# A change to a kernel

A Trainium2 kernel in raw Bass. Each change is traced through the code before it is run; then its result is given, and at the end why.

## The inputs

From the reference program:

~~~python
kernel_name = 'mk_gnn_preln_d4_gnn_r8_2d5fc3'
~~~

The reference program's inputs, by name, type and shape:

~~~text
x: float32 [6250, 64]
src: int32 [200000]
dst: int32 [200000]
edge_attr_32: float32 [200000, 32]
L0_gnn_W1: float32 [64, 64]
L0_gnn_b1: float32 [64]
L0_gnn_W2: float32 [64, 64]
L0_gnn_b2: float32 [64]
L1_gnn_We_k: float32 [64, 1, 64]
L1_gnn_We_b: float32 [1, 64]
L1_gnn_Ws_k: float32 [64, 64]
L1_gnn_Ws_b: float32 [64]
L1_gnn_Wr_k: float32 [64, 1, 64]
L1_gnn_Wr_b: float32 [1, 64]
L1_gnn_Wa_k: float32 [64, 1]
L1_gnn_Wa_b: float32 [1]
L2_gnn_w_self1: float32 [64, 64]
L2_gnn_b_self1: float32 [64]
L2_gnn_w_s2d1: float32 [64, 64]
L2_gnn_b_s2d1: float32 [64]
L2_gnn_w_d2s1: float32 [64, 64]
L2_gnn_b_d2s1: float32 [64]
L2_gnn_w_self2: float32 [64, 64]
L2_gnn_b_self2: float32 [64]
L2_gnn_w_s2d2: float32 [64, 64]
L2_gnn_b_s2d2: float32 [64]
L2_gnn_w_d2s2: float32 [64, 64]
L2_gnn_b_d2s2: float32 [64]
L3_gnn_W1n: float32 [64, 128]
L3_gnn_b1n: float32 [128]
L3_gnn_W2n: float32 [128, 64]
L3_gnn_b2n: float32 [64]
L3_gnn_W1e: float32 [32, 64]
L3_gnn_b1e: float32 [64]
L3_gnn_W2e: float32 [64, 64]
L3_gnn_b2e: float32 [64]
L3_gnn_res_w: float32 [1]
L3_gnn_dp_scale: float32 [1]
L3_gnn_gamma: float32 [64]
L3_gnn_beta: float32 [64]
~~~

## The kernel

This version passes the check below. Parts that the changes do not touch are left out, as marked.

~~~python
from contextlib import ExitStack
import concourse.bass as bass
from concourse import mybir
ALU = mybir.AluOpType
ACT = mybir.ActivationFunctionType
AX_X = mybir.AxisListType.X
F32 = mybir.dt.float32
BF16 = mybir.dt.bfloat16
I32 = mybir.dt.int32
P = 128
N_NODES, D, E_EDGES, DE = 6250, 64, 200000, 32
NT = 49
NP = NT * P
# ... lines 14 to 20 stand in the diff
EP = G * GE
T = G * GT
GH = G // 2
SHIFT = 13
PITCH = 1 << SHIFT
TAG = 0x40000000
LESS = 2048.0
EPS = 1e-5
BIG = 1e30
assert NP >= N_NODES and G % 2 == 0 and GE + NP <= PITCH and LESS > GE
class Steps:
    def __init__(self, eng, sem, base=0, turn=0, per=0):
        self.eng, self.sem, self.base, self.turn, self.per, self.n = eng, sem, base, turn, per, 0
    def did(self, instruction, by=1):
        instruction.then_inc(self.sem, by)
        self.n += by
    def wait(self):
        self.eng.wait_ge(self.sem, self.turn * self.per + self.base + self.n)
    def link(self, instruction):
        self.did(instruction)
        self.wait()
def prefetch_row(dram, row, width):
    return dram.rearrange("(a n) -> a n", a=1)[:, bass.ds(row, width)].to_broadcast([P, width])
def build_program(nc, a, out, dbg):
    top = ExitStack()
    passing = {"scope": ExitStack(), "numbers": []}
    def sem(name, keep=False):
        if keep:
            return top.enter_context(nc.semaphore(name))
        handle = passing["scope"].enter_context(nc.semaphore(name))
        passing["numbers"].append(handle)
        return handle
    def end_phase():
# ... lines 54 to 78 left out
    def keep(name, shape, dt):
        return top.enter_context(nc.sbuf_tensor(name, shape, dt))
    x_sb = keep("x_sb", [P, NT, D], F32)
    y_sb = keep("y_sb", [P, NT, D], F32)
    h_sb = keep("h_sb", [P, NT, D], F32)
    t_sb = keep("t_sb", [P, NT, D], F32)
    h3 = keep("h3", [P, NT, 3 * D], BF16)
# ... lines 86 to 100 left out
    with ExitStack() as c:
        def sb(name, shape, dt):
            return c.enter_context(nc.sbuf_tensor(name, shape, dt))
# ... lines 104 to 113 left out
        with nc.Block() as block:
# ... lines 115 to 135 left out
            def _(act):
                act.wait_ge(vs, 1)
                with act.Fori(0, NT) as i:
                    act.dma_start(adj_rows[bass.ds(i * P, P), 0:NP], zero_b[:]).then_inc(zr, 16)
# ... lines 140 to 162 left out
    with ExitStack() as c:
        def sb(name, shape, dt):
            return c.enter_context(nc.sbuf_tensor(name, shape, dt))
# ... lines 166 to 169 left out
        earlier = sb("earlier", [P, 2 * GE - P], F32)
# ... lines 171 to 181 left out
        with nc.Block() as block:
# ... lines 183 to 206 left out
            def _(dve):
# ... lines 208 to 214 left out
                def turn(i, first):
                    t = Steps(dve, vs1, turn=i, per=5 * 2)
                    for b in range(2):
                        dve.wait_ge(rows[b], i * 16 + 16)
                        for k in range(GT):
                            col = bass.ds((i * 2 + b) * GT + k, 1)
                            w = earlier[:, GE - P - k * P:2 * GE - P - k * P]
                            last = nc.vector.scalar_tensor_tensor(
                                out=junk[:, k, :], in0=key_row[:, b, :].bitcast(F32), scalar=key_c[:, col].bitcast(F32),
                                in1=w, op0=ALU.is_equal, op1=ALU.mult, accum_out=tally[:, b, k:k + 1])
# ... lines 225 to 229 left out
                        t.link(nc.vector.tensor_scalar(slot[:, b, :], key_c[:, bass.ds((i * 2 + b) * GT, GT)], TAG - 1, None,
# ... lines 231 to 239 left out
            def _(pool):
# ... lines 241 to 245 left out
                def turn(i, first):
                    for b in range(2):
# ... lines 248 to 252 left out
                        for k in range(GT):
                            nc.gpsimd.indirect_dma_start(
                                adj_d, bass.IndirectOffsetOnAxis(ap=slot[:, b, k:k + 1], axis=0),
# ... lines 256 to 263 left out
    with ExitStack() as c:
        def sb(name, shape, dt):
            return c.enter_context(nc.sbuf_tensor(name, shape, dt))
        R_IN = 3
        blk = sb("blk", [P, R_IN, NB, BW], BF16)
        blkT = sb("blkT", [P, R_IN, NB, BW], BF16)
        in_part = sb("in_part", [P, NT, NBLK], F32)
        out_part = sb("out_part", [P, NT, NBLK], F32)
        psT = [c.enter_context(nc.psum_tensor(f"psT{j}", [P, BW], BF16)) for j in range(NB)]
# ... lines 273 to 278 left out
        with nc.Block() as block:
            @block.sync
            def _(sp):
                def turn(i, first):
                    for C in range(NBLK):
                        if not (first and C < R_IN):
                            sp.wait_ge(turned, before(C, i) * NB)
                            sp.wait_ge(summed, before(C, i))
                        sp.dma_start(blk[:, C % R_IN], adj_rows[bass.ds(i * BW, BW), C * BW:(C + 1) * BW]
# ... lines 288 to 292 left out
            def _(pe):
                def turn(i, first):
                    for C in range(NBLK):
                        pe.wait_ge(loaded[C % R_IN], i * (16 * uses[C % R_IN]) + 16 * (C // R_IN + 1))
                        for j in range(NB):
                            if not (first and C == 0):
                                pe.wait_ge(moved, i * (NBLK * NB) + ((C - 1) * NB + j + 1))
                            for t in range(NB):
                                mm = nc.tensor.transpose(psT[j][:, t * P:(t + 1) * P],
                                                         blk[:, C % R_IN, t, j * P:(j + 1) * P], identb[:])
                            mm.then_inc(turned, 1)
# ... lines 304 to 307 left out
            def _(act):
                def turn(i, first):
                    for C in range(NBLK):
# ... lines 311 to 313 left out
                        for j in range(NB):
                            act.wait_ge(turned, i * (NBLK * NB) + (C * NB + j + 1))
                            nc.scalar.activation(blkT[:, C % R_IN, j, :], psT[j][:], ACT.Copy,
                                                 accum_out=out_part[:, C * NB + j, bass.ds(i, 1)]).then_inc(moved, 1)
                        act.wait_ge(moved, i * (NBLK * NB) + ((C + 1) * NB))
                        act.dma_start(adjT_d[C * BW:(C + 1) * BW, bass.ds(i * BW, BW)].rearrange("(t p) s -> p t s", p=P),
# ... lines 320 to 326 left out
            def _(dve):
                with dve.Fori(0, NBLK) as i:
                    for C in range(NBLK):
                        dve.wait_ge(loaded[C % R_IN], i * (16 * uses[C % R_IN]) + 16 * (C // R_IN + 1))
                        nc.vector.tensor_reduce(in_part[:, bass.ds(i * NB, NB), C], blk[:, C % R_IN], AX_X,
                                                ALU.add).then_inc(summed, 1)
                dve.wait_ge(summed, NBLK * NBLK)
                dve.wait_ge(moved, NBLK * NBLK * NB)
# ... lines 335 to 337 left out
    with ExitStack() as c:
        def sb(name, shape, dt):
            return c.enter_context(nc.sbuf_tensor(name, shape, dt))
# ... lines 341 to 352 left out
        low = sb("low", [P, NT], F32)
        alive = sb("alive", [P, NT], F32)
        ps_in = c.enter_context(nc.psum_tensor("ps_in", [P, NT], F32))
        ps_tot = c.enter_context(nc.psum_tensor("ps_tot", [P, NT], F32))
        vs, pl, mm_s, rooted = sem("n_dve"), sem("n_pool"), sem("n_pe"), sem("n_root")
        with nc.Block() as block:
# ... lines 359 to 376 left out
            def _(dve):
# ... lines 378 to 390 left out
                s.link(nc.vector.tensor_tensor_scan(cum_t[:], ones[:, 0:NT], tot[:], 0.0, ALU.mult, ALU.add))
# ... lines 392 to 406 left out
                s.link(nc.vector.tensor_scalar(low[:], ei[:, 1, :], float(P - 1), None, ALU.not_equal))
                s.link(nc.vector.tensor_scalar(alive[:], deg_in[:], 0.0, None, ALU.is_gt))
                s.link(nc.vector.tensor_mul(own_end[:], low[:], alive[:]))
# ... lines 410 to 413 left out
    def each(row):
        return row.unsqueeze(2).to_broadcast([P, NT, D])
    def along(vector):
        return vector.unsqueeze(1).to_broadcast([P, NT, D])
    def row_of(name, width=D):
        return a[name].rearrange("(a n) -> a n", a=1).to_broadcast([P, width])
    def split(s):
        for part in range(3):
            src = h_sb if part == 0 else t_sb
            s.link(nc.vector.tensor_copy(h3[:, :, part * D:(part + 1) * D], src[:]))
            if part < 2:
                s.link(nc.vector.tensor_sub(t_sb[:], src[:], h3[:, :, part * D:(part + 1) * D]))
    def norm_phase(tag, scale, with_split):
        with ExitStack() as c:
            mean = c.enter_context(nc.sbuf_tensor(f"mean{tag}", [P, NT], F32))
            var = c.enter_context(nc.sbuf_tensor(f"var{tag}", [P, NT], F32))
            std = c.enter_context(nc.sbuf_tensor(f"std{tag}", [P, NT], F32))
            rstd = c.enter_context(nc.sbuf_tensor(f"rstd{tag}", [P, NT], F32))
            vs, rooted = sem(f"ln_dve{tag}"), sem(f"ln_root{tag}")
            with nc.Block() as block:
                @block.scalar
                def _(act):
                    act.wait_ge(vs, 6)
                    nc.scalar.sqrt(std[:], var[:]).then_inc(rooted, 1)
                @block.vector
                def _(dve):
                    s = Steps(dve, vs)
                    s.link(nc.vector.tensor_reduce(mean[:], x_sb[:], AX_X, ALU.add))
                    s.link(nc.vector.tensor_scalar_mul(mean[:], mean[:], 1.0 / D))
                    s.link(nc.vector.tensor_sub(h_sb[:], x_sb[:], each(mean[:])))
                    s.link(nc.vector.tensor_mul(t_sb[:], h_sb[:], h_sb[:]))
                    s.link(nc.vector.tensor_reduce(var[:], t_sb[:], AX_X, ALU.add))
                    s.link(nc.vector.tensor_scalar(var[:], var[:], 1.0 / D, EPS, ALU.mult, ALU.add))
                    dve.wait_ge(rooted, 1)
                    s.link(nc.vector.reciprocal(rstd[:], std[:]))
                    if scale is not None:
                        s.link(nc.vector.tensor_mul(rstd[:], rstd[:], scale[:]))
                    s.link(nc.vector.tensor_scalar_max(h_sb[:], h_sb[:], 0.0))
                    s.link(nc.vector.tensor_mul(h_sb[:], h_sb[:], each(rstd[:])))
                    if with_split:
                        split(s)
        end_phase()
    sw_load = [sem(f"s_load{q}", keep=True) for q in range(4)]
    sw_used, sw_high, sw_low, sw_made, sw_taken, sw_w, sw_chain = (
        sem(n, keep=True) for n in ("s_used", "s_high", "s_low", "s_made", "s_taken", "s_weights", "s_chain"))
    sweeps = [0]
    def sweep(matrix, weight, scale, accumulate):
        n = sweeps[0]
        sweeps[0] += 1
        RING = 4
        uses = [len(range(q, NBLK, RING)) for q in range(RING)]
# ... lines 465 to 479 stand in the diff
            with nc.Block() as block:
                @block.sync
                def _(sp):
                    sp.dma_start(w2[0:D, :], a[weight]).then_inc(sw_w, 16)
                    sp.dma_start(w2[D:P, :], a[weight]).then_inc(sw_w, 16)
                    def turn(i, first):
                        for kb in range(NBLK):
                            if not (first and kb < RING):
                                sp.wait_ge(sw_used, before(kb, i))
                            sp.dma_start(ring[:, kb % RING], matrix[kb * BW:(kb + 1) * BW, bass.ds(i * BW, BW)]
                                         .rearrange("(t p) s -> p t s", p=P)).then_inc(sw_load[kb % RING], 16)
                    turn(0, True)
                    with sp.Fori(1, NBLK) as i:
                        turn(i, False)
                @block.tensor
                def _(pe):
                    pe.wait_ge(sw_w, 32 * (n + 1))
                    with pe.Fori(0, NBLK) as i:
                        pe.wait_ge(sw_high, i + (tb + 1))
                        pe.wait_ge(sw_low, i + (tb + 1))
                        for kb in range(NBLK):
                            q = kb % RING
# ... lines 502 to 521 stand in the diff
                    if n == 0:
# ... lines 523 to 529 stand in the diff
                        dve.sem_inc(sw_high, 1)
# ... lines 531 to 537 stand in the diff
                        if accumulate:
                            nc.vector.tensor_mul(tmp[:], ps_y[:], sc).then_inc(sw_taken, 1)
                            dve.wait_ge(sw_taken, i + (tb + 2))
                            nc.vector.tensor_add(y_sb[:, nodes, :], y_sb[:, nodes, :], tmp[:]).then_inc(sw_chain, 1)
                        else:
                            nc.vector.tensor_mul(y_sb[:, nodes, :], ps_y[:], sc).then_inc(sw_taken, 1)
    def bias_phase(tag, biases, factors, work):
        with ExitStack() as c:
            rows = c.enter_context(nc.sbuf_tensor(f"rows{tag}", [P, len(biases), D], F32))
            ld, vs = sem(f"bias_load{tag}"), sem(f"bias_dve{tag}")
            with nc.Block() as block:
                @block.sync
                def _(sp):
                    for r, name in enumerate(biases):
                        sp.dma_start(rows[:, r, :], row_of(name)).then_inc(ld, 16)
                @block.vector
                def _(dve):
                    dve.wait_ge(ld, 16 * len(biases))
                    work(Steps(dve, vs), rows)
        end_phase()
    norm_phase("0", norm_out, True)
    sweep(adjT_d, "L0_gnn_W1", norm_in, False)
    def between(s, rows):
        s.link(nc.vector.tensor_add(h_sb[:], y_sb[:], along(rows[:, 0, :])))
        s.link(nc.vector.tensor_scalar_max(h_sb[:], h_sb[:], 0.0))
        s.link(nc.vector.tensor_mul(h_sb[:], h_sb[:], each(norm_out[:])))
        split(s)
    bias_phase("0a", ["L0_gnn_b1"], None, between)
    sweep(adjT_d, "L0_gnn_W2", norm_in, False)
    def close0(s, rows):
        s.link(nc.vector.tensor_add(x_sb[:], x_sb[:], y_sb[:]))
        s.link(nc.vector.tensor_add(x_sb[:], x_sb[:], along(rows[:, 0, :])))
    bias_phase("0b", ["L0_gnn_b2"], None, close0)
    if dbg and dbg["stop"] == "L0":
        return finish_debug(nc, top, sem, dbg, {"x": x_sb[:]})
    def node_product(tag, width, fill, local=(), stores=(), hidden=False, prepare=None, extra_bias=None, factor=None):
        per_bank = min(NB, 512 // width)
        banks = -(-NB // per_bank)
        with ExitStack() as c:
            def sb(name, shape, dt=F32):
                return c.enter_context(nc.sbuf_tensor(name + tag, shape, dt))
            wid = P if hidden else width
            wcat = sb("wcat", [D + 1, wid])
            hst = sb("hst", [P, NB, D])
            hT = sb("hT", [D + 1, BW])
            stage = sb("stage", [P, NB, width])
            ps_x = c.enter_context(nc.psum_tensor("ps_x" + tag, [D, 2, 512], F32))
            ps_m = c.enter_context(nc.psum_tensor("ps_m" + tag, [P, banks, 512], F32))
            if hidden:
# ... lines 587 to 594 stand in the diff
            hid_made, hid_out, hid_act, prep, chain = (
                sem(f"{n}{tag}") for n in ("np_hid", "np_hidout", "np_hidact", "np_prep", "np_chain"))
            extra = prepare(c) if prepare else None
            loads = [0]
            with nc.Block() as block:
                @block.sync
                def _(sp):
                    loads[0] = 16 * fill(sp, wcat, wl, extra)
                    if hidden:
                        sp.dma_start(w2n[:], a["L3_gnn_W2n"]).then_inc(wl, 16)
                        sp.dma_start(b2n[:], row_of("L3_gnn_b2n")).then_inc(wl, 16)
                        sp.dma_start(dps[:], row_of("L3_gnn_dp_scale", 1)).then_inc(wl, 16)
                        loads[0] += 48
                    def turn(i):
                        sp.wait_ge(taken, i + 1)
                        for cols, rows in stores:
                            sp.dma_start(rows[bass.ds(i * BW, BW), :].rearrange("(t p) d -> p t d", p=P),
                                         stage[:, :, cols]).then_inc(stored, 16)
                    if stores:
                        with sp.Fori(0, NBLK) as i:
                            turn(i)
                        sp.wait_ge(stored, 16 * len(stores) * NBLK)
                @block.tensor
                def _(pe):
                    pe.wait_ge(wl, loads[0])
                    if extra is not None:
                        extra["pe"](pe, prep)
                    def turn(i, first):
                        pe.wait_ge(copied, i + 1)
                        pe.nop(nofuse=True)
                        for j in range(NB):
                            tr = nc.tensor.transpose(ps_x[:, j // 4, (j % 4) * P:(j % 4 + 1) * P], hst[:, j, :], ident[:])
                        tr.then_inc(turned, 1)
                        pe.wait_ge(moved, i * 2 + 2)
# ... lines 629 to 644 stand in the diff
                        mm.then_inc(made, 1)
                    turn(0, True)
                    with pe.Fori(1, NBLK) as i:
                        turn(i, False)
                @block.scalar
                def _(act):
                    def turn(i, first):
                        act.wait_ge(turned, i + 1)
                        if not first:
                            act.wait_ge(made, i)
                        nc.scalar.copy(hT[0:D, 0:512], ps_x[:, 0, :]).then_inc(moved, 1)
# ... lines 656 to 662 stand in the diff
                @block.vector
                def _(dve):
                    nc.vector.memset(hT[D:D + 1, :], 1.0).then_inc(prep, 1)
                    if extra is not None:
                        extra["dve"](dve, prep, wl, loads[0])
                    else:
                        dve.sem_inc(prep, 1)
                    dve.wait_ge(wl, loads[0])
                    def turn(i, first):
                        nodes = bass.ds(i * NB, NB)
                        if not first:
# ... lines 674 to 682 stand in the diff
                        ct = Steps(dve, chain, turn=i, per=banks + (2 if hidden else 0))
                        for b in range(banks):
                            w = min(per_bank, NB - b * per_bank)
                            ct.did(nc.vector.tensor_copy(
                                stage[:, b * per_bank:b * per_bank + w, :],
                                ps_m[:, b, 0:w * width].rearrange("p (j f) -> p j f", j=w)))
                        ct.wait()
                        if hidden:
                            ct.link(nc.vector.tensor_add(stage[:], stage[:], b2n[:].unsqueeze(1).to_broadcast([P, NB, D])))
                            ct.link(nc.vector.tensor_scalar(stage[:], stage[:], dps[:, 0:1], None, ALU.mult))
                        for cols, keep_in in local:
                            nc.vector.tensor_copy(keep_in[:, nodes, :], stage[:, :, cols]).then_inc(sw_chain, 1)
                        dve.nop(nofuse=True)
                        dve.sem_inc(taken, 1)
                    turn(0, True)
                    with dve.Fori(1, NBLK) as i:
                        turn(i, False)
        end_phase()
    def dst_rows(g):
        return dstf_d[1:EP + 1].rearrange("(a n) -> a n", a=1)[:, bass.ds(g * GE, GE)].to_broadcast([P, GE])
    def part_rows(table, g):
        return table[bass.ds(g * GE, GE), :].rearrange("(p k) d -> p (k d)", p=P)
    def collect(tag, finish):
        with ExitStack() as c:
            def sb(name, shape, dt=F32):
                return c.enter_context(nc.sbuf_tensor(name + tag, shape, dt))
            last_row = sb("last_row", [P, 2, GT * D])
            iota_i = sb("iota_i", [P, P], I32)
            iota_f = sb("iota_f", [P, P])
            shifted = sb("shifted", [P, NT, 2 * GT])
            node0 = sb("node0", [P, NT])
            node0_i = sb("node0_i", [P, NT], I32)
            hot = sb("hot", [P, 2, 2 * GT, P])
            ps_c = c.enter_context(nc.psum_tensor("ps_c" + tag, [P, 2, 512], F32))
# ... lines 717 to 719 left out
            with nc.Block() as block:
# ... lines 721 to 726 left out
                def _(pool):
                    nc.gpsimd.iota(iota_i[:], pattern=[[1, P]], base=0, channel_multiplier=0).then_inc(pl, 1)
                    nc.gpsimd.iota(node0_i[:], pattern=[[P, NT]], base=0, channel_multiplier=0).then_inc(pl, 1)
                    for t in range(NT):
                        nc.gpsimd.indirect_dma_start(y_sb[:, t, :], None, part_d,
                                                     bass.IndirectOffsetOnAxis(ap=end_row[:, t:t + 1], axis=0)).then_inc(got, 16)
                @block.tensor
                def _(pe):
                    pe.wait_ge(ld, 32)
                    def node_tile(t2, i, first):
# ... lines 737 to 739 left out
                        for q in range(2 * GT):
                            mm = nc.tensor.matmul(ps_c[:, t2, 0:D], hot[0:GH, t2, q, :],
                                                  last_row[0:GH, q // GT, (q % GT) * D:(q % GT + 1) * D],
                                                  start=q == 0, stop=q == 2 * GT - 1)
                        mm.then_inc(picked, 1)
# ... lines 745 to 751 left out
                def _(dve):
# ... lines 753 to 756 left out
                    s.link(nc.vector.tensor_sub(
                        shifted[0:GH], last_id[0:GH].rearrange("p h k -> p (h k)").unsqueeze(1).to_broadcast([GH, NT, 2 * GT]),
                        node0[0:GH, :].unsqueeze(2).to_broadcast([GH, NT, 2 * GT])))
                    dve.wait_ge(got, 16 * NT)
                    s.link(nc.vector.tensor_mul(y_sb[:], y_sb[:], each(own_end[:])))
                    def node_tile(t2, i, first):
                        if not first:
                            dve.wait_ge(picked, i - 1)
                        one = iota_f[0:GH, :].unsqueeze(1).to_broadcast([GH, 2 * GT, P])
                        at = shifted[0:GH, bass.ds(i, 1), :].rearrange("p a q -> p (a q)").unsqueeze(2) \
                            .to_broadcast([GH, 2 * GT, P])
                        nc.vector.tensor_tensor(hot[0:GH, t2], one, at, ALU.is_equal).then_inc(hots, 1)
                    def take(t2, i):
                        dve.wait_ge(picked, i + 1)
                        node = y_sb[:, bass.ds(i, 1), :].rearrange("p a d -> p (a d)")
# ... lines 772 to 786 left out
    def l1_prepare(c):
        weT = c.enter_context(nc.sbuf_tensor("weT", [D, D + 1], F32))
        ws = c.enter_context(nc.sbuf_tensor("ws", [D, D], F32))
        wsb = c.enter_context(nc.sbuf_tensor("wsb", [D + 1, D], F32))
        ps_w = c.enter_context(nc.psum_tensor("ps_w", [D + 1, D], F32))
# ... lines 792 to 794 left out
        def dve(eng, prep, wl, loads):
            eng.wait_ge(wl, loads)
            eng.wait_ge(fused, 1)
            nc.vector.tensor_copy(both["wcat"][:, 0:D], ps_w[:]).then_inc(fused, 1)
            eng.wait_ge(fused, 2)
            nc.vector.tensor_add(both["wcat"][D:D + 1, 0:D], both["wcat"][D:D + 1, 0:D], wsb[D:D + 1, :]).then_inc(prep, 1)
        both = {"pe": pe, "dve": dve, "weT": weT, "ws": ws, "wsb": wsb}
        return both
    def l1_fill(sp, wcat, wl, extra):
        extra["wcat"] = wcat
        for dst, src in ((wcat[0:D, D:2 * D], a["L1_gnn_We_k"].rearrange("f h d -> f (h d)")),
                         (wcat[D:D + 1, D:2 * D], a["L1_gnn_We_b"]),
                         (wcat[0:D, 2 * D:3 * D], a["L1_gnn_Wr_k"].rearrange("f h d -> f (h d)")),
                         (wcat[D:D + 1, 2 * D:3 * D], a["L1_gnn_Wr_b"]),
# ... lines 809 to 813 left out
    node_product("n1", 3 * D, l1_fill, local=[(slice(2 * D, 3 * D), y_sb)],
                 stores=[(slice(0, 2 * D), send_d), (slice(2 * D, 3 * D), recv_d)], prepare=l1_prepare)
    with ExitStack() as c:
        tile_first = c.enter_context(nc.sbuf_tensor("tile_first", [P, 2, GT, D], F32))
        put, got, wrote = sem("z_put", keep=True), sem("z_got", keep=True), sem("z_wrote")
        with nc.Block() as block:
            @block.gpsimd
            def _(pool):
                for h in range(2):
                    for k in range(GT):
                        nc.gpsimd.indirect_dma_start(
                            tile_first[0:GH, h, k, :], None, recv_d,
                            bass.IndirectOffsetOnAxis(ap=first_id[0:GH, h, k:k + 1], axis=0)).then_inc(got, 16)
                for t in range(NT):
                    nc.gpsimd.indirect_dma_start(recvz_d, bass.IndirectOffsetOnAxis(ap=start_row[:, t:t + 1], axis=0),
                                                 y_sb[:, t, :], None).then_inc(put, 16)
# ... lines 830 to 839 left out
    logit = logit_scope.enter_context(nc.sbuf_tensor("logit", [P, T], F32))
    with ExitStack() as c:
        def sb(name, shape, dt=F32):
            return c.enter_context(nc.sbuf_tensor(name, shape, dt))
# ... lines 844 to 847 left out
        same = sb("same", [P, 2, GT, P])
# ... lines 849 to 857 left out
        two = sb("two", [P, 1])
        ps_r = c.enter_context(nc.psum_tensor("ps_r", [P, 2, 512], F32))
# ... lines 860 to 866 left out
        with nc.Block() as block:
            @block.sync
            def _(sp):
                sp.dma_start(wa[:], a["L1_gnn_Wa_k"].rearrange("m o -> o m").to_broadcast([P, D])).then_inc(wl, 16)
# ... lines 871 to 882 left out
            def _(pool):
                def turn(i, first):
                    for b in range(2):
# ... lines 886 to 892 left out
                        for k in range(GT):
                            nc.gpsimd.indirect_dma_start(
                                sent[:, b, k, :], None, send_d,
                                bass.IndirectOffsetOnAxis(ap=idx[:, b, k:k + 1], axis=0)).then_inc(gathered[b], 16)
# ... lines 897 to 900 left out
            def _(pe):
                def turn(i, first):
                    for b in range(2):
# ... lines 904 to 907 left out
                        for k in range(GT):
                            mm = nc.tensor.matmul(ps_r[:, b, k * D:(k + 1) * D], same[:, b, k, :],
                                                  zrow[:, b, k * D:(k + 1) * D], start=True, stop=True)
                        mm.then_inc(spread, 1)
# ... lines 912 to 915 left out
            def _(act):
                nc.scalar.preload_act_table_set("natural_log_exp_and_others")
                act.wait_ge(dened, 1)
                def turn(i, first):
                    for b in range(2):
# ... lines 921 to 923 left out
                        nc.scalar.copy(pack[:, b, :].rearrange("p (k d) -> p k d", d=D), sent[:, b, :, D:2 * D]) \
                            .then_inc(packed, 1)
                        act.wait_ge(packed, i * 2 + (b + 1))
                        act.dma_start(emb_d[bass.ds(i * 2 + b, 1)].rearrange("a p f -> p (a f)"), pack[:, b, :]) \
# ... lines 928 to 933 left out
                        nc.scalar.activation(den[:, b, :], den[:, b, :], ACT.Exp, scale=-1.0).then_inc(inverted, 1)
# ... lines 935 to 940 left out
            def _(dve):
# ... lines 942 to 945 left out
                def front(i, b, first, last):
# ... lines 947 to 950 left out
                    nc.vector.tensor_tensor(
                        same[:, b], drow[:, b, :].rearrange("p (k e) -> p k e", k=GT),
                        dst_c[:, bass.ds(g * GT, GT)].unsqueeze(2).to_broadcast([P, GT, P]),
# ... lines 954 to 959 left out
                    if not last:
                        nc.vector.tensor_copy(idx[:, b, :], src_c[:, bass.ds(g * GT + 2 * GT, GT)]).then_inc(fetched, 1)
                    dve.wait_ge(summed, i * 2 + (b + 1))
                    nc.vector.tensor_scalar_min(xc[:, b, :], xs[:, b, :], 20.0).then_inc(bent, 1)
                def middle(i, b):
                    dve.wait_ge(exped, i * 2 + (b + 1))
                    m = Steps(dve, mids, turn=i, per=4, base=2 * b)
                    m.link(nc.vector.scalar_tensor_tensor(out=tt[:, b, :], in0=u[:, b, :], scalar=2.0, in1=u[:, b, :],
                                                          op0=ALU.add, op1=ALU.mult))
                    m.did(nc.vector.tensor_mul(qq[:, b, :], tt[:, b, :], xs[:, b, :]))
                def back(i, b):
# ... lines 971 to 973 left out
                    ct.link(nc.vector.scalar_tensor_tensor(out=tt[:, b, :], in0=tt[:, b, :], scalar=2.0, in1=den[:, b, :],
                                                           op0=ALU.add, op1=ALU.mult))
                    ct.link(nc.vector.scalar_tensor_tensor(out=tt[:, b, :], in0=tt[:, b, :], scalar=2.0, in1=den[:, b, :],
                                                           op0=ALU.subtract, op1=ALU.mult))
                    ct.link(nc.vector.tensor_mul(qq[:, b, :], qq[:, b, :], tt[:, b, :]))
                    q3 = qq[:, b, :].rearrange("p (k d) -> p k d", d=D)
                    ct.link(nc.vector.tensor_mul(q3, q3, wa[:].unsqueeze(1).to_broadcast([P, GT, D])))
                    nc.vector.tensor_reduce(logit[:, bass.ds((i * 2 + b) * GT, GT)], q3, AX_X, ALU.add).then_inc(tted, 1)
# ... lines 982 to 995 left out
                nc.vector.tensor_scalar(logit[:], logit[:], -1.0, wab[:, 0:1], ALU.mult, ALU.add).then_inc(dened, 1)
# ... lines 997 to 1005 left out
    with ExitStack() as c:
        def sb(name, shape, dt=F32):
            return c.enter_context(nc.sbuf_tensor(name, shape, dt))
        turn_s = sb("turn_s", [P, NTB, P])
        ps_t = [c.enter_context(nc.psum_tensor(f"ps_t{q}", [P, P], F32)) for q in range(2)]
# ... lines 1011 to 1017 left out
        one = sb("one", [1, 1])
        ps_g = c.enter_context(nc.psum_tensor("ps_g", [1, 2, P], F32))
        ps_c1 = c.enter_context(nc.psum_tensor("ps_c1", [P, 1], F32))
# ... lines 1021 to 1026 left out
        with nc.Block() as block:
# ... lines 1028 to 1063 left out
            def _(act):
                for c0 in range(NTB):
                    act.wait_ge(turned, c0 + 1)
                    w = tile_block(c0)
                    nc.scalar.copy(turn_s[0:w, c0, :], ps_t[c0 % 2][0:w, :]).then_inc(moved, 1)
                act.wait_ge(ex, 1)
                nc.scalar.activation(expo[:], lin[:], ACT.Exp).then_inc(ex, 1)
                for c0 in range(NTB):
                    w = tile_block(c0)
                    act.wait_ge(turned, NTB + c0 + 1)
                    nc.scalar.copy(logit[:, c0 * P:c0 * P + w], ps_t[c0 % 2][:, 0:w]).then_inc(back_t, 1)
            @block.vector
            def _(dve):
# ... lines 1077 to 1081 left out
                s.did(nc.vector.tensor_scalar(gap[:], cont[:], -1.0, BIG, ALU.add, ALU.mult))
                s.link(nc.vector.tensor_scalar(is_end[:], nxt[:], -1.0, 1.0, ALU.mult, ALU.add))
# ... lines 1084 to 1102 left out
                scan(1, segmax, nxt, ends_v, 0.0, ALU.mult, ALU.add, True)
# ... lines 1104 to 1106 left out
                scan(2, run, cont, expo, 0.0, ALU.mult, ALU.add, False)
                s.link(nc.vector.tensor_mul(ends_v[:], run[:], is_end[:]))
                scan(3, segmax, nxt, ends_v, 0.0, ALU.mult, ALU.add, True)
# ... lines 1110 to 1118 left out
    with ExitStack() as c:
        def sb(name, shape, dt=F32):
            return c.enter_context(nc.sbuf_tensor(name, shape, dt))
        drow = sb("w_drow", [P, RB, GE])
        emb = sb("w_emb", [P, RB, GT * D])
        same = sb("w_same", [P, RB, GT, P])
        part = sb("w_part", [P, RB, GT * D])
        ps_p = c.enter_context(nc.psum_tensor("ps_p", [P, RB, 512], F32))
# ... lines 1127 to 1133 left out
        with nc.Block() as block:
            @block.sync
            def _(sp):
                def turn(i, first):
                    for b in range(RB):
# ... lines 1139 to 1142 left out
                        sp.dma_start(emb[:, b, :], emb_d[bass.ds(g, 1)].rearrange("a p f -> p (a f)")).then_inc(loaded[b], 16)
                turns(sp, turn)
            @block.vector
            def _(dve):
                def turn(i, first):
                    for b in range(RB):
# ... lines 1149 to 1151 left out
                        for k in range(GT):
                            col = bass.ds((i * RB + b) * GT + k, 1)
                            last = nc.vector.tensor_scalar(same[:, b, k, :], drow[:, b, k * P:(k + 1) * P], dst_c[:, col],
                                                           logit[:, col], ALU.is_equal, ALU.mult)
# ... lines 1156 to 1158 left out
            def _(pe):
                def turn(i, first):
                    for b in range(RB):
# ... lines 1162 to 1164 left out
                        for k in range(GT):
                            mm = nc.tensor.matmul(ps_p[:, b, k * D:(k + 1) * D], same[:, b, k, :], emb[:, b, k * D:(k + 1) * D],
                                                  start=True, stop=True)
                        mm.then_inc(summed, 1)
                turns(pe, turn)
            @block.scalar
            def _(act):
                def turn(i, first):
                    for b in range(RB):
# ... lines 1174 to 1176 left out
                        nc.scalar.copy(part[:, b, :], ps_p[:, b, :]).then_inc(moved, 1)
# ... lines 1178 to 1184 left out
    def close1(s):
        s.link(nc.vector.tensor_add(x_sb[:], x_sb[:], y_sb[:]))
# ... lines 1187 to 1189 left out
    def sage_fill(n):
        def fill(sp, wcat, wl, extra):
            sp.dma_start(wcat[0:D, :], a[f"L2_gnn_w_self{n}"]).then_inc(wl, 16)
            sp.dma_start(wcat[D:D + 1, :], a[f"L2_gnn_b_self{n}"].rearrange("(a n) -> a n", a=1)).then_inc(wl, 16)
            return 2
        return fill
    def sage(n):
        node_product(f"s{n}", D, sage_fill(n), local=[(slice(0, D), y_sb)])
        sweep(adjT_d, f"L2_gnn_w_s2d{n}", half_in, True)
        sweep(adj_rows, f"L2_gnn_w_d2s{n}", half_out, True)
    def half_biases(s, rows):
        s.link(nc.vector.tensor_add(rows[:, 0, :], rows[:, 0, :], rows[:, 1, :]))
        s.link(nc.vector.tensor_scalar_mul(rows[:, 0, :], rows[:, 0, :], 0.5))
        s.link(nc.vector.tensor_add(y_sb[:], y_sb[:], along(rows[:, 0, :])))
    def between2(s, rows):
        half_biases(s, rows)
        s.link(nc.vector.tensor_scalar_max(h_sb[:], y_sb[:], 0.0))
        split(s)
    def close2(s, rows):
        half_biases(s, rows)
        s.link(nc.vector.tensor_add(x_sb[:], x_sb[:], y_sb[:]))
# ... lines 1211 to 1218 left out
    def hidden_fill(sp, wcat, wl, extra):
        sp.dma_start(wcat[0:D, :], a["L3_gnn_W1n"]).then_inc(wl, 16)
        sp.dma_start(wcat[D:D + 1, :], a["L3_gnn_b1n"].rearrange("(a n) -> a n", a=1)).then_inc(wl, 16)
        return 2
    node_product("n3", D, hidden_fill, stores=[(slice(0, D), xt_d)], hidden=True)
    with ExitStack() as c:
        def sb(name, shape, dt=F32):
            return c.enter_context(nc.sbuf_tensor(name, shape, dt))
# ... lines 1227 to 1231 left out
        w2 = sb("g_w2", [P, D])
        b2 = sb("g_b2", [1, GT, D])
        one_r = sb("g_one", [1, P])
        hid = sb("g_hid", [P, 2, GE])
        same = sb("g_same", [P, RB, GT, P])
        msg = sb("g_msg", [P, RB, GT * D])
        part = sb("g_part", [P, RB, GT * D])
        ps_1 = c.enter_context(nc.psum_tensor("ps_1", [P, 2, 2, 512], F32))
        ps_e = c.enter_context(nc.psum_tensor("ps_e", [P, 2, 512], F32))
        ps_p = c.enter_context(nc.psum_tensor("ps_p3", [P, 2, 512], F32))
# ... lines 1242 to 1246 left out
        with nc.Block() as block:
            @block.sync
            def _(sp):
                row = lambda n: a[n].rearrange("(a n) -> a n", a=1)
                for half in range(2):
                    sp.dma_start(w1[0:DE, half * D:(half + 1) * D], a["L3_gnn_W1e"]).then_inc(wl, 16)
                    sp.dma_start(w1[DE:DE + 1, half * D:(half + 1) * D], row("L3_gnn_b1e")).then_inc(wl, 16)
                    sp.dma_start(w2[half * D:(half + 1) * D, :], a["L3_gnn_W2e"]).then_inc(wl, 16)
                for k in range(GT):
                    sp.dma_start(b2[:, k, :], row("L3_gnn_b2e")).then_inc(wl, 16)
                def turn(i, first):
                    for b in range(RB):
# ... lines 1259 to 1262 left out
                        sp.dma_start(attr[0:DE, b, :], a["attr_T"][:, bass.ds(g * GE, GE)]).then_inc(loaded[b], 16)
# ... lines 1264 to 1266 left out
            def _(pool):
                def turn(i, first):
                    for b in range(RB):
# ... lines 1270 to 1274 left out
                        for k in range(GT):
                            nc.gpsimd.indirect_dma_start(
                                xg[:, b, k, :], None, xt_d,
                                bass.IndirectOffsetOnAxis(ap=idx[:, b, k:k + 1], axis=0)).then_inc(gathered[b], 16)
                turns(pool, turn)
            @block.tensor
            def _(pe):
                pe.wait_ge(prep, 5)
                def turn(i, first):
                    for b in range(RB):
# ... lines 1285 to 1288 left out
                        for half in range(2):
                            mm = nc.tensor.matmul(ps_1[:, b % 2, half, :], w1[:], attr[:, b, half * 512:(half + 1) * 512],
                                                  start=True, stop=True)
                        mm.then_inc(h1, 1)
# ... lines 1293 to 1296 left out
                        for k in range(GT):
                            mm = nc.tensor.matmul(ps_e[:, b % 2, k * D:(k + 1) * D], hid[:, b % 2, k * P:(k + 1) * P], w2[:],
                                                  start=False, stop=k == GT - 1)
                        mm.then_inc(gates, 1)
                        if not (first and b == 0):
                            sums(i if b else i - 1, (b - 1) % RB, first and b <= 2)
                def sums(i, b, first):
# ... lines 1304 to 1307 left out
                    for k in range(GT):
                        mm = nc.tensor.matmul(ps_p[:, b % 2, k * D:(k + 1) * D], same[:, b, k, :], msg[:, b, k * D:(k + 1) * D],
                                              start=True, stop=True)
                    mm.then_inc(summed, 1)
# ... lines 1312 to 1314 left out
            def _(act):
                def store(i, b, first):
# ... lines 1317 to 1319 left out
                    nc.scalar.copy(part[:, b, :], ps_p[:, b % 2, :]).then_inc(moved, 1)
                    act.wait_ge(moved, i * RB + (b + 1))
                    act.dma_start(part_rows(part_d, i * RB + b), part[:, b, :]).then_inc(stored[b], 16)
                def turn(i, first, second=False):
                    for b in range(RB):
# ... lines 1325 to 1327 left out
                        nc.scalar.activation(hid[:, b % 2, :], ps_1[:, b % 2].rearrange("p a n -> p (a n)"), ACT.Relu) \
# ... lines 1329 to 1341 left out
            def _(dve):
# ... lines 1343 to 1346 left out
                nc.vector.tensor_scalar_mul(w2[D:P, :], w2[D:P, :], -0.1).then_inc(prep, 1)
# ... lines 1348 to 1350 left out
                def turn(i, first, last=False):
                    for b in range(RB):
# ... lines 1353 to 1356 left out
                        nc.vector.tensor_tensor(
                            same[:, b], drow[:, b, :].rearrange("p (k e) -> p k e", k=GT),
                            dst_c[:, bass.ds(g * GT, GT)].unsqueeze(2).to_broadcast([P, GT, P]),
# ... lines 1360 to 1362 left out
                        if not last:
                            nc.vector.tensor_copy(idx[:, b, :], src_c[:, bass.ds((g + RB) * GT, GT)]).then_inc(fetched, 1)
# ... lines 1365 to 1371 left out
    with ExitStack() as c:
        rows = c.enter_context(nc.sbuf_tensor("rows3", [P, 2, D], F32))
        res = c.enter_context(nc.sbuf_tensor("res3", [P, 1], F32))
        mean, var, std, rstd = (c.enter_context(nc.sbuf_tensor(n, [P, NT], F32)) for n in ("mean4", "var4", "std4", "rstd4"))
# ... lines 1376 to 1383 left out
        def close3(s):
            s.link(nc.vector.scalar_tensor_tensor(out=h_sb[:].rearrange("p t d -> p (t d)"),
                                                  in0=y_sb[:].rearrange("p t d -> p (t d)"), scalar=res[:, 0:1],
                                                  in1=h_sb[:].rearrange("p t d -> p (t d)"), op0=ALU.mult, op1=ALU.add))
# ... lines 1388 to 1392 left out
            s.link(nc.vector.tensor_scalar(var[:], var[:], 1.0 / D, EPS, ALU.mult, ALU.add))
# ... lines 1394 to 1465 left out
~~~

## The check

Each version is built for the chip and then run in the instruction-level simulator with its race detector on. The run must end, and the outputs must be finite and agree with the reference within bounds. A version can fail by a data race, a semaphore race, a deadlock, NaN or inf, wrong values, a read of memory that it has not written, or a refusal by the build. The simulator fills memory that was never written with NaN and refuses most reads of bytes that still belong to an earlier tile.

## Change 1, to the kernel above

~~~diff
--- before.py
+++ after.py
@@ -14,7 +14,7 @@
 NB = 7
 NBLK = NT // NB
 BW = NB * P
-HW = BW // 2
+SPLIT = (4 * P, (NB - 4) * P)
 GT = 8
 GE = GT * P
 G = -(-E_EDGES // GE)
@@ -465,15 +465,13 @@
         tb = n * NBLK
         with ExitStack() as c:
             ring = c.enter_context(nc.sbuf_tensor(f"ring{n}", [P, RING, NB, BW], BF16))
-            high = c.enter_context(nc.sbuf_tensor(f"high{n}", [P, 2, HW], F32))
-            low = c.enter_context(nc.sbuf_tensor(f"low{n}", [D, 2, HW], F32))
+            high = c.enter_context(nc.sbuf_tensor(f"high{n}", [P, BW], F32))
+            low = c.enter_context(nc.sbuf_tensor(f"low{n}", [P, SPLIT[0]], F32))
             w2 = c.enter_context(nc.sbuf_tensor(f"w2_{n}", [P, D], F32))
             tmp = c.enter_context(nc.sbuf_tensor(f"swt{n}", [P, NB, D], F32))
             ps_h = c.enter_context(nc.psum_tensor(f"ps_h{n}", [P, 2, 512], F32))
-            ps_l = c.enter_context(nc.psum_tensor(f"ps_l{n}", [P, 2, 512], F32))
+            ps_l = c.enter_context(nc.psum_tensor(f"ps_l{n}", [P, 512], F32))
             ps_y = c.enter_context(nc.psum_tensor(f"ps_y{n}", [P, NB, D], F32))
-            hv = high[:].rearrange("p a b -> p (a b)")
-            lv = low[:].rearrange("p a b -> p (a b)")
             def before(kb, i):
                 held = kb - RING if kb >= RING else max(range(kb % RING, NBLK, RING)) - NBLK
                 return i * NBLK + (tb * NBLK + held + 1)
@@ -502,20 +500,21 @@
                             pe.wait_ge(sw_load[q], i * (16 * uses[q]) + 16 * (tb * uses[q] + kb // RING + 1))
                             for t in range(NB):
                                 k = kb * NB + t
-                                for half in range(2):
-                                    cols = ring[:, q, t, half * HW:(half + 1) * HW]
-                                    nc.tensor.matmul(ps_h[:, half, 0:HW], h3[:, k, 0:P], cols, start=k == 0, stop=k == NT - 1)
-                                for half in range(2):
-                                    cols = ring[:, q, t, half * HW:(half + 1) * HW]
-                                    mm = nc.tensor.matmul(ps_l[0:D, half, 0:HW], h3[:, k, P:P + D], cols, start=k == 0,
-                                                          stop=k == NT - 1)
+                                moving = [ring[:, q, t, h * SPLIT[0]:h * SPLIT[0] + SPLIT[h]] for h in range(2)]
+                                for h in range(2):
+                                    nc.tensor.matmul(ps_h[:, h, 0:SPLIT[h]], h3[:, k, 0:P], moving[h], start=k == 0, stop=k == NT - 1)
+                                for h in range(2):
+                                    mm = nc.tensor.matmul(ps_l[h * D:(h + 1) * D, 0:SPLIT[h]], h3[:, k, P:P + D], moving[h],
+                                                          start=k == 0, stop=k == NT - 1)
                             mm.then_inc(sw_used, 1)
                         pe.wait_ge(sw_high, i + (tb + 2))
                         pe.wait_ge(sw_low, i + (tb + 2))
                         pe.wait_ge(sw_taken, i + (tb + 1))
                         for j in range(NB):
-                            nc.tensor.matmul(ps_y[:, j, :], hv[:, j * P:(j + 1) * P], w2[:], start=True, stop=False)
-                            mm = nc.tensor.matmul(ps_y[:, j, :], lv[:, j * P:(j + 1) * P], w2[0:D, :], start=False, stop=True)
+                            h, col = j // 4, (j % 4) * P
+                            nc.tensor.matmul(ps_y[:, j, :], high[:, j * P:(j + 1) * P], w2[:], start=True, stop=False)
+                            mm = nc.tensor.matmul(ps_y[:, j, :], low[h * D:(h + 1) * D, col:col + P], w2[h * D:(h + 1) * D, :],
+                                                  start=False, stop=True)
                         mm.then_inc(sw_made, 1)
                 @block.scalar
                 def _(act):
@@ -523,7 +522,8 @@
                         act.sem_inc(sw_low, 1)
                     with act.Fori(0, NBLK) as i:
                         act.wait_ge(sw_used, i * NBLK + (tb * NBLK + NBLK))
-                        nc.scalar.copy(low[:], ps_l[0:D, :, 0:HW]).then_inc(sw_low, 1)
+                        nc.scalar.copy(low[0:D, :], ps_l[0:D, :])
+                        nc.scalar.copy(low[D:P, 0:SPLIT[1]], ps_l[D:P, 0:SPLIT[1]]).then_inc(sw_low, 1)
                 @block.vector
                 def _(dve):
                     if n == 0:
@@ -531,7 +531,8 @@
                         dve.sem_inc(sw_taken, 1)
                     with dve.Fori(0, NBLK) as i:
                         dve.wait_ge(sw_used, i * NBLK + (tb * NBLK + NBLK))
-                        nc.vector.tensor_copy(high[:], ps_h[:, :, 0:HW]).then_inc(sw_high, 1)
+                        nc.vector.tensor_copy(high[:, 0:SPLIT[0]], ps_h[:, 0, :])
+                        nc.vector.tensor_copy(high[:, SPLIT[0]:BW], ps_h[:, 1, 0:SPLIT[1]]).then_inc(sw_high, 1)
                         dve.wait_ge(sw_made, i + (tb + 1))
                         nodes = bass.ds(i * NB, NB)
                         sc = scale[:, nodes].unsqueeze(2).to_broadcast([P, NB, D])
@@ -587,8 +588,8 @@
                 w2n = sb("w2n", [P, D])
                 b2n = sb("b2n", [P, D])
                 dps = sb("dps", [P, 1])
-                hid = sb("hid", [P, 2, HW])
-                act_h = sb("act_h", [P, 2, HW])
+                hid = sb("hid", [P, 2, 512])
+                act_h = sb("act_h", [P, BW])
                 ps_hid = c.enter_context(nc.psum_tensor("ps_hid" + tag, [P, 2, 512], F32))
             copied, turned, moved, made, taken, stored, wl = (
                 sem(f"{n}{tag}") for n in ("np_copied", "np_turned", "np_moved", "np_made", "np_taken", "np_stored", "np_w"))
@@ -629,16 +630,16 @@
                         pe.wait_ge(prep, 2)
                         if hidden:
                             for half in range(2):
-                                mm = nc.tensor.matmul(ps_hid[:, half, 0:HW], wcat[:], hT[:, half * HW:(half + 1) * HW],
-                                                      start=True, stop=True)
+                                mm = nc.tensor.matmul(ps_hid[:, half, 0:SPLIT[half]], wcat[:],
+                                                      hT[:, half * 512:half * 512 + SPLIT[half]], start=True, stop=True)
                             mm.then_inc(hid_made, 1)
-                            pe.wait_ge(hid_act, i + 1)
+                            pe.wait_ge(hid_act, i * 2 + 2)
                         if not first:
                             pe.wait_ge(taken, i)
                         for j in range(NB):
                             dst = ps_m[:, j // per_bank, (j % per_bank) * width:(j % per_bank + 1) * width]
                             if hidden:
-                                lhs, rhs = act_h[:].rearrange("p a b -> p (a b)")[:, j * P:(j + 1) * P], w2n[:]
+                                lhs, rhs = act_h[:, j * P:(j + 1) * P], w2n[:]
                             else:
                                 lhs, rhs = hT[:, j * P:(j + 1) * P], wcat[:]
                             mm = nc.tensor.matmul(dst, lhs, rhs, start=True, stop=True)
@@ -656,7 +657,9 @@
                         nc.scalar.copy(hT[0:D, 512:BW], ps_x[:, 1, 0:BW - 512]).then_inc(moved, 1)
                         if hidden:
                             act.wait_ge(hid_made, i + 1)
-                            nc.scalar.copy(hid[:], ps_hid[:, :, 0:HW]).then_inc(hid_out, 1)
+                            for half in range(2):
+                                nc.scalar.activation(hid[:, half, 0:SPLIT[half]], ps_hid[:, half, 0:SPLIT[half]], ACT.Copy,
+                                                     scale=0.1).then_inc(hid_out, 1)
                     turn(0, True)
                     with act.Fori(1, NBLK) as i:
                         turn(i, False)
@@ -674,9 +677,11 @@
                             dve.wait_ge(turned, i)
                         nc.vector.tensor_copy(hst[:], h_sb[:, nodes, :]).then_inc(copied, 1)
                         if hidden:
-                            dve.wait_ge(hid_out, i + 1)
-                            nc.vector.scalar_tensor_tensor(out=act_h[:], in0=hid[:], scalar=0.1, in1=hid[:], op0=ALU.mult,
-                                                           op1=ALU.max).then_inc(hid_act, 1)
+                            dve.wait_ge(hid_out, i * 2 + 2)
+                            for half in range(2):
+                                nc.vector.tensor_tensor(act_h[:, half * 512:half * 512 + SPLIT[half]],
+                                                        ps_hid[:, half, 0:SPLIT[half]], hid[:, half, 0:SPLIT[half]],
+                                                        ALU.max).then_inc(hid_act, 1)
                         dve.wait_ge(made, i + 1)
                         if stores and not first:
                             dve.wait_ge(stored, i * (16 * len(stores)))
~~~

### Trace

1. Diff in order.
 - `HW` (448) becomes `SPLIT = (512, 384)`; the sum is 896 = `BW`.
 - Sweep buffers: `high` [128, 896] F32, `low` [128, 512] F32, `ps_l` [128, 512] (one bank). `hv`/`lv` go.
 - Sweep PE: `ps_h[:, h, 0:SPLIT[h]]`, `ps_l[h * D:(h + 1) * D, 0:SPLIT[h]]`; the `ps_y` products read `high` and a half of `low` and `w2`.
 - Sweep ACT: two copies to `low`, one `sw_low` increment. Sweep DVE: two copies to `high`, one `sw_high` increment.
 - Hidden node product: `hid` [128, 2, 512], `act_h` [128, 896]; PE splits at 512 and waits `hid_act` at `i * 2 + 2`; ACT writes 0.1 times `ps_hid` in two halves, two `hid_out`; DVE waits `i * 2 + 2` and takes the max of `ps_hid` and `hid`, two `hid_act`.

2. Moving slices. h=0 gives `ring[:, q, t, 0:512]`, h=1 gives `512:896`. Each output has at most 512 fp32, which is 2048 bytes and one bank. `ps_h` half h starts at h*2048. `ps_y` has 7*64*4 = 1792 bytes. Allocated in turn after `ps_h` (4096) and `ps_l` (2048), it starts at 6144, a bank boundary. No output crosses a bank.

3. Do the two groups open in the `ps_l` bank destroy each other? At k=0, h=0 starts on partitions 0-63 and h=1 then starts on 64-127; from k=1 to 48 neither has a start. The Trainium skill's PSUM page says that the clear covers the bank times the 32-partition quadrants written. Group 0 touches quadrants 0 and 1, group 1 touches 2 and 3. The second start leaves group 0's bits set, and k=1 adds in both. Columns 384:512 of partitions 64-127 are never written, so the readers of them matter (step 5).

4. Are these outputs legal? The stationary `h3[:, k, P:P + D]` is [128, 64], giving M=64 at output partition 0 or 64, column tiles 0 and 64. Different column tiles may use one bank on disjoint partitions, as that page quotes. Both use all 128 rows, so they are not different row tiles.

5. ACT copies. First: `low[0:D, :]` from `ps_l[0:D, :]`, 64 x 512, all written by group 0. Second: `low[D:P, 0:384]` from `ps_l[D:P, 0:384]`, all written by group 1. The unwritten corner is not read here. DVE: `high[:, 0:512]` from bank 0 in full, `high[:, 512:896]` from 384 written columns.

6. Products. For j=0: `high[:, 0:128]`, h=0, col=0. For j=3: `low[0:64, 384:512]`. For j=4: h=1, col=0, `low[64:128, 0:128]`, which holds node columns 512:640, matching `high[:, 512:640]`. For j=6: `low[64:128, 256:384]`, the last written column. `w2[64:128]` is loaded by the second DMA with the same weight and covered by `pe.wait_ge(sw_w, 32 * (n + 1))`. Both operands start at partition 64. Values and bounds hold.

7. Could row tiles 0 and 64 write the `ps_y` bank together? Low products for j=3 use rows 0-63 and for j=4 rows 64-127. Between them stands `high[:, 4 * P:5 * P]` with K=128, which uses every row group. It shares rows with both neighbours, so the two small tiles are never adjacent. For j=4,5,6 the same row tile is used again, with a full one between. The collision condition does not arise in this order.

8. `start=True` for each j clears the bits of the whole `ps_y` bank. The low product for j follows its high product directly, and no earlier j accumulates again. The sums stand.

9. Is the first ACT copy complete when `sw_low` rises? Only the second has `.then_inc(sw_low, 1)`. The PSUM page calls the ScalarE and VectorE queues strict FIFO, and the increment is attached to an engine instruction, not to a nop. The two copies are independent, so neither reads the other's output. The same reading serves `high`. This rests on completion order within one engine; it is the softest point, since the page's FIFO wording does not spell out every completion.

10. Sweep counts. With tb=0, after the initial increment `sw_low`=1; trip 0 needs 1, then 2 after the copies. Trip 3 needs 4, then 5. Trip 6 ends at 8, and the next sweep (tb=7) starts at i + 8. One increment per trip remains, so the count is unchanged. Reuse: DVE writes `high` for trip i+1 after its wait on `sw_made` of trip i. ACT writes `low` for trip i+1 after `sw_used` of trip i+1, which PE raises behind its trip-i products. PE overwrites `ps_l` only after `sw_low`, and `ps_h` only after `sw_high`.

11. Bank conflict between ACT and DVE: ACT reads the `ps_l` bank while DVE reads the two `ps_h` banks. They are separate.

12. Hidden path. PE writes `ps_hid[:, 0, 0:512]` from `hT[:, 0:512]` and half 1 from `hT[:, 512:896]`, after `moved` reaches `i * 2 + 2`. ACT waits `hid_made` i+1 and writes `hid`, raising `hid_out` to 2 in turn 0, 8 in turn 3, 14 in turn 6. DVE waits 2, 8, 14; PE waits the same on `hid_act`. No deadlock in these counts.

13. DVE now reads PSUM. `ps_hid` is its only PSUM input and `hid` is SBUF, so the single-PSUM-input rule holds. ACT has finished both halves before DVE starts, so no bank is read by both at once. max(x, 0.1x) equals the old expression. Copy with an immediate scale computes 0.1 times the input.

14. Reuse there: does PE overwrite `ps_hid` under the new DVE reader? PE passes `pe.wait_ge(hid_act, i * 2 + 2)` in turn i before turn i+1 starts. ACT overwrites `hid` in turn i+1 only after `hid_made` i+2, raised behind that wait. DVE overwrites `act_h` after `made` i+1. All three are ordered.

15. `act_h[:, j * P:(j + 1) * P]` reaches 896 at j=6, all written. Space: `low` shrinks by 1536 bytes and `hid` grows by 512. Any use of `HW` in lines left out cannot be seen.

16. Weighing: no fault follows from the printed lines. The riskiest accesses are PE's read of `low[0:D]` behind an increment on the second copy, closed by the in-order ACT queue, and the shared `ps_l` bank, closed by disjoint quadrants. The forecast is a pass; the remaining danger is a race report on the copies without increments.

Verdict before the run: it passes the check (chance of passing: 85 in 100).

### Result

The version failed with a data race.

~~~text
PsumBankConflict: PSUM bank conflict (core 0): PE WRITE(ps_y0) and the earlier PE WRITE(ps_y0) both use PSUM bank 3, partitions 0-31, and nothing orders them: the earlier instruction is PE instruction #2607 and engine PE is only synchronized with PE instructions through #2599. PSUM collision: two Tensor Engine matmuls from different row tiles (stationary operands at SBUF partitions 0 and 64, tiling mode 64x128) write the same PSUM bank quadrant (partitions 0-127 and 0-127) without ordering. The PE array runs different row tiles of one tiling mode concurrently; on trn2 this is NRT error 1004 (PSUM_COLLISION) at 4 or more fp32 columns per matmul and silently wrong sums at 1-2 columns.
Prior Instruction I-2860 :  PE Matmult out=[dt.float32@ps_y0_set+192:[[448, 128], [1, 64]]] in=[dt.float32@w2_0_set:[[64, 64], [1, 64]], dt.float32@low0_set+384:[[512, 64], [1, 128]]] start_tensor_calc=False stop_tensor_calc=True tile_size=(64, 128) tile_position=(0, 0) 
Current Instruction I-2862 :  PE Matmult out=[dt.float32@ps_y0_set+256:[[448, 128], [1, 64]]] in=[dt.float32@w2_0_set+4096:[[64, 64], [1, 64]], dt.float32@low0_set+32768:[[512, 64], [1, 128]]] start_tensor_calc=False stop_tensor_calc=True tile_size=(64, 128) tile_position=(64, 0) 
~~~

## Trying a fix

The message names two TensorE writes to `ps_y0`: I-2860, PE instruction #2607, at offset 192 (j=3, row tile 0), and I-2862 at offset 256 (j=4, row tile 64). All of `ps_y`, 7 * 64 * 4 = 1792 bytes, lies in bank 3. The added `h, col = j // 4, (j % 4) * P` and `low[h * D:(h + 1) * D, ...]` move the 64-row operands to partition 64 from j=4. Only the full-height high product stands between; it is no semaphore wait, so step 7 was wrong to count it as ordering. PE is synchronized only through #2599. A repair needs a wait between row tiles or separate banks. A pitch of `P` columns puts j=0..3 in bank 3 and j=4..6 in bank 4, keeping packed `low` and all counts. No other printed product starts its operands at partition 64.

~~~diff
--- before.py
+++ after.py
@@ -472,5 +472,5 @@
             ps_h = c.enter_context(nc.psum_tensor(f"ps_h{n}", [P, 2, 512], F32))
             ps_l = c.enter_context(nc.psum_tensor(f"ps_l{n}", [P, 512], F32))
-            ps_y = c.enter_context(nc.psum_tensor(f"ps_y{n}", [P, NB, D], F32))
+            ps_y = c.enter_context(nc.psum_tensor(f"ps_y{n}", [P, NB, P], F32))
             def before(kb, i):
                 held = kb - RING if kb >= RING else max(range(kb % RING, NBLK, RING)) - NBLK
@@ -513,6 +513,6 @@
                         for j in range(NB):
                             h, col = j // 4, (j % 4) * P
-                            nc.tensor.matmul(ps_y[:, j, :], high[:, j * P:(j + 1) * P], w2[:], start=True, stop=False)
-                            mm = nc.tensor.matmul(ps_y[:, j, :], low[h * D:(h + 1) * D, col:col + P], w2[h * D:(h + 1) * D, :],
+                            nc.tensor.matmul(ps_y[:, j, 0:D], high[:, j * P:(j + 1) * P], w2[:], start=True, stop=False)
+                            mm = nc.tensor.matmul(ps_y[:, j, 0:D], low[h * D:(h + 1) * D, col:col + P], w2[h * D:(h + 1) * D, :],
                                                   start=False, stop=True)
                         mm.then_inc(sw_made, 1)
@@ -538,9 +538,9 @@
                         sc = scale[:, nodes].unsqueeze(2).to_broadcast([P, NB, D])
                         if accumulate:
-                            nc.vector.tensor_mul(tmp[:], ps_y[:], sc).then_inc(sw_taken, 1)
+                            nc.vector.tensor_mul(tmp[:], ps_y[:, :, 0:D], sc).then_inc(sw_taken, 1)
                             dve.wait_ge(sw_taken, i + (tb + 2))
                             nc.vector.tensor_add(y_sb[:, nodes, :], y_sb[:, nodes, :], tmp[:]).then_inc(sw_chain, 1)
                         else:
-                            nc.vector.tensor_mul(y_sb[:, nodes, :], ps_y[:], sc).then_inc(sw_taken, 1)
+                            nc.vector.tensor_mul(y_sb[:, nodes, :], ps_y[:, :, 0:D], sc).then_inc(sw_taken, 1)
     def bias_phase(tag, biases, factors, work):
         with ExitStack() as c:
~~~

Row tile 0 now writes only bank 3 and row tile 64 only bank 4, in every trip. `ps_y` takes 7 * 512 = 3584 bytes from 6144 to 9728, inside 16 KiB, and each product stays in one bank. Both readers skip the unwritten columns, and no semaphore count changes. The single read over two banks resembles the old `ps_h` copy. The main remaining risk is a fault in the hidden node product, which the early stop hid. Chance of passing: 88 in 100.

The patched version passed the check.

The pass confirms that the whole check runs clean, hidden node product included; the patched version was not run on a chip. The patch cures the fault by placement and adds no wait. The try named a wait and separate banks as the only repairs; starting the operands of every 64-row product at partition 0 again would also remove the second row tile, but it would give up the packed `low`. It keeps the packed `low` and both 512/384 splits, and gives up one bank: with `ps_y` in two, a sweep holds five again, as before the change. The printed code shows no other place to mend.

## Why change 1 failed

The deciding rule is on the Trainium skill's PSUM page and in the message: two matmuls from different row tiles of one tiling mode must not write one bank × quadrant without ordering between them. Disjoint columns do not help. Before the change every low product read `lv` and `w2[0:D, :]`, both from partition 0, so the 64-row products used row tile 0 alone and queue order was enough.

The page measures error 1004 for such row tiles at 4 or more columns; here there are 64. Whether the K=128 product issued between keeps these two apart on a chip was not run, so harm there is unclear.

The trace in hindsight. Step 7 went wrong. It asked the right question about j=3 and j=4, then closed it with "The collision condition does not arise in this order". It took non-adjacency for order, although the PSUM page leaves the synchronization of row tiles to software and the `for j in range(NB)` loop holds no wait. Step 2 had already placed all of `ps_y` in one bank.

Step 16 then left this pair out and ranked the `sw_low` increment and the `ps_l` bank as riskiest. Step 4 had applied the row-tile rule rightly to `ps_l`, where both matmuls use all 128 rows. Step 9 drew completion from "strict FIFO"; the patched version keeps those single increments and passes, which settles nothing about a chip.

To carry over. When a change moves some matmul operands to another start partition with K below 128, list each row tile's output bank × quadrant. Writes from two different row tiles of one tiling mode to one bank × quadrant must be ordered, for example by a wait or an explicit drain, or moved apart, for example into separate banks; a full-array matmul issued between them did not count as order for this checker.
